# A change to a kernel

A Trainium2 kernel in raw Bass. Each change is traced through the code before it is run; then its result is given, and at the end why.

## The reference

~~~python
import numpy as np
import jax
import jax.numpy as jnp
def _softmax(x, axis=-1):
    return jax.nn.softmax(x, axis=axis)
def _gelu(x):
    return jax.nn.gelu(x, approximate=True)
def _silu(x):
    return jax.nn.silu(x)
def _sigmoid(x):
    return jax.nn.sigmoid(x)
def _layernorm(x, axis=-1, eps=1e-05):
    m = jnp.mean(x, axis=axis, keepdims=True)
    v = jnp.var(x, axis=axis, keepdims=True)
    return (x - m) / jnp.sqrt(v + eps)
def _scatter_add(tgt, idx, src, axis=0):
    return tgt.at[idx].add(src)
def _segment_sum(src, seg, n):
    return jax.ops.segment_sum(src, seg, n)
kernel_name = 'mk_adaln_d1_jaxref_r4_6dfda8'
def setup_inputs(seed: int=0):
    np.random.seed(seed)
    _w = jnp.asarray
    def _L0_attn_setup():
        import jax, jax.numpy as jnp
        import numpy as np
        N_HEADS = 16
        EMBED = 256
        HEAD = EMBED // N_HEADS
        key = jax.random.key(seed)
        k1, k2, k3, k4, k5 = jax.random.split(key, 5)
        x = jax.random.normal(k1, (2, 512, EMBED), dtype=jnp.float32)
        s_in = 1.0 / np.sqrt(EMBED)
        W_qkv = jax.random.uniform(k2, (3 * EMBED, EMBED), minval=-s_in, maxval=s_in, dtype=jnp.float32)
        b_qkv = jax.random.uniform(k3, (3 * EMBED,), minval=-s_in, maxval=s_in, dtype=jnp.float32)
        W_out = jax.random.uniform(k4, (EMBED, EMBED), minval=-s_in, maxval=s_in, dtype=jnp.float32)
        b_out = jax.random.uniform(k5, (EMBED,), minval=-s_in, maxval=s_in, dtype=jnp.float32)
        return {'x': x, 'W_qkv': W_qkv, 'b_qkv': b_qkv, 'W_out': W_out, 'b_out': b_out}
    _L0_attn_in = _L0_attn_setup()
    def _L0_ffn_setup():
        import jax, jax.numpy as jnp
        import numpy as np
        B, S, D, H = (8, 256, 256, 1024)
        E, R = (3, 8)
        SCALING = 1.0 / R
        def _mole(x, W, b, A, Bm, Rw):
            gates = jax.nn.softmax(jnp.einsum('bsd,de->bse', x, Rw), axis=-1)
            base = jnp.einsum('bsd,dh->bsh', x, W) + b
            z = jnp.einsum('bsd,edr->ebsr', x, A)
            zg = z * jnp.transpose(gates, (2, 0, 1))[..., None]
            lora = jnp.einsum('ebsr,erh->bsh', zg, Bm)
            return base + SCALING * lora
        key = jax.random.key(seed)
        ks = jax.random.split(key, 12)
        s = lambda k, shape, scale: jax.random.normal(k, shape, dtype=jnp.float32) * scale
        return {'x': s(ks[0], (B, S, D), 1.0), 'W1': s(ks[1], (D, H), D ** (-0.5)), 'b1': jnp.zeros((H,), jnp.float32), 'A1': s(ks[2], (E, D, R), D ** (-0.5)), 'B1': s(ks[3], (E, R, H), 0.0) + s(ks[4], (E, R, H), R ** (-0.5)), 'R1': s(ks[5], (D, E), D ** (-0.5)), 'W2': s(ks[6], (H, D), H ** (-0.5)), 'b2': jnp.zeros((D,), jnp.float32), 'A2': s(ks[7], (E, H, R), H ** (-0.5)), 'B2': s(ks[8], (E, R, D), R ** (-0.5)), 'R2': s(ks[9], (H, E), H ** (-0.5))}
    _L0_ffn_in = _L0_ffn_setup()
    _L0_c = _w((lambda *s: np.random.randn(*s).astype(np.float32) * 0.05)(2, 256))
    _L0_wmod = _w((lambda *s: np.random.randn(*s).astype(np.float32) * 0.05)(256, 6 * 256) * 256 ** (-0.5))
    _d = {'L0_attn_x': _L0_attn_in['x'], 'L0_attn_W_qkv': _L0_attn_in['W_qkv'], 'L0_attn_b_qkv': _L0_attn_in['b_qkv'], 'L0_attn_W_out': _L0_attn_in['W_out'], 'L0_attn_b_out': _L0_attn_in['b_out'], 'L0_ffn_W1': _L0_ffn_in['W1'], 'L0_ffn_b1': _L0_ffn_in['b1'], 'L0_ffn_A1': _L0_ffn_in['A1'], 'L0_ffn_B1': _L0_ffn_in['B1'], 'L0_ffn_R1': _L0_ffn_in['R1'], 'L0_ffn_W2': _L0_ffn_in['W2'], 'L0_ffn_b2': _L0_ffn_in['b2'], 'L0_ffn_A2': _L0_ffn_in['A2'], 'L0_ffn_B2': _L0_ffn_in['B2'], 'L0_ffn_R2': _L0_ffn_in['R2'], 'L0_c': _L0_c, 'L0_wmod': _L0_wmod}
    _x0 = _d['L0_attn_x']
    _d['L0_attn_x'] = jax.random.normal(jax.random.fold_in(jax.random.key(seed), 1), (2, 2048, 256), dtype=_x0.dtype)
    del _x0
    return _d
def reference(L0_attn_x, L0_attn_W_qkv, L0_attn_b_qkv, L0_attn_W_out, L0_attn_b_out, L0_ffn_W1, L0_ffn_b1, L0_ffn_A1, L0_ffn_B1, L0_ffn_R1, L0_ffn_W2, L0_ffn_b2, L0_ffn_A2, L0_ffn_B2, L0_ffn_R2, L0_c, L0_wmod):
    def _L0_attn_ref(x, W_qkv, b_qkv, W_out, b_out):
        import jax, jax.numpy as jnp
        import numpy as np
        N_HEADS = 16
        EMBED = 256
        HEAD = EMBED // N_HEADS
        n, seq_len, _ = x.shape
        qkv = x @ W_qkv.T + b_qkv
        q, k, v = jnp.split(qkv, 3, axis=2)
        def heads(t):
            return t.reshape(n, seq_len, N_HEADS, HEAD).transpose(0, 2, 1, 3)
        q, k, v = (heads(q), heads(k), heads(v))
        logits = jnp.einsum('bhqd,bhkd->bhqk', q, k) / jnp.sqrt(jnp.float32(HEAD))
        causal = jnp.tril(jnp.ones((seq_len, seq_len), dtype=bool))
        logits = jnp.where(causal[None, None], logits, -jnp.inf)
        attn = jax.nn.softmax(logits, axis=-1)
        o = jnp.einsum('bhqk,bhkd->bhqd', attn, v)
        o = o.transpose(0, 2, 1, 3).reshape(n, seq_len, EMBED)
        return o @ W_out.T + b_out
    def _L0_ffn_ref(x, W1, b1, A1, B1, R1, W2, b2, A2, B2, R2):
        import jax, jax.numpy as jnp
        import numpy as np
        B, S, D, H = (8, 256, 256, 1024)
        E, R = (3, 8)
        SCALING = 1.0 / R
        def _mole(x, W, b, A, Bm, Rw):
            gates = jax.nn.softmax(jnp.einsum('bsd,de->bse', x, Rw), axis=-1)
            base = jnp.einsum('bsd,dh->bsh', x, W) + b
            z = jnp.einsum('bsd,edr->ebsr', x, A)
            zg = z * jnp.transpose(gates, (2, 0, 1))[..., None]
            lora = jnp.einsum('ebsr,erh->bsh', zg, Bm)
            return base + SCALING * lora
        h = _mole(x, W1, b1, A1, B1, R1)
        h = jax.nn.relu(h)
        return _mole(h, W2, b2, A2, B2, R2)
    x = L0_attn_x
    mod = (_silu(L0_c) @ L0_wmod).reshape(L0_c.shape[0], 6, 1, -1)
    sa, ca, ga, sb, cb, gb = (mod[:, 0], mod[:, 1], mod[:, 2], mod[:, 3], mod[:, 4], mod[:, 5])
    ga = (2 * (ga >= 0) - 1) * jnp.maximum(jnp.abs(ga), 0.25)
    gb = (2 * (gb >= 0) - 1) * jnp.maximum(jnp.abs(gb), 0.25)
    h = _layernorm(x, axis=-1) * (1 + ca) + sa
    x = x + ga * _L0_attn_ref(h, L0_attn_W_qkv, L0_attn_b_qkv, L0_attn_W_out, L0_attn_b_out)
    h = _layernorm(x, axis=-1) * (1 + cb) + sb
    x = x + gb * _L0_ffn_ref(h, L0_ffn_W1, L0_ffn_b1, L0_ffn_A1, L0_ffn_B1, L0_ffn_R1, L0_ffn_W2, L0_ffn_b2, L0_ffn_A2, L0_ffn_B2, L0_ffn_R2)
    return x
_drawn_inputs = setup_inputs
def setup_inputs(seed=0):
    import zlib
    import numpy as np
    out = dict(_drawn_inputs(seed))
    spreads = {'L0_ffn_b1': (0.0, 0.469), 'L0_ffn_b2': (0.0, 1.518)}
    factors = {'L0_attn_W_qkv': 8.0,
     'L0_attn_b_qkv': 8.0,
     'L0_attn_W_out': 6.946,
     'L0_attn_b_out': 27.97,
     'L0_ffn_A1': 3.677,
     'L0_ffn_B1': 3.716,
     'L0_ffn_R1': 7.047,
     'L0_ffn_A2': 3.802,
     'L0_ffn_B2': 3.921,
     'L0_ffn_R2': 6.618}
    for name, (base, spread) in spreads.items():
        noise = np.random.default_rng([zlib.crc32(name.encode()), seed]).standard_normal(out[name].shape)
        drawn = base * np.exp(spread * noise) if base else spread * noise
        out[name] = jnp.asarray(drawn.astype(out[name].dtype))
    for name, factor in factors.items():
        out[name] = (out[name] * factor).astype(out[name].dtype)
    return out
~~~

## The kernel

This version passes the check below. Parts that the changes do not touch are left out, as marked.

~~~python
from contextlib import ExitStack
import concourse.bass as bass
from concourse import mybir
P = 128
F32 = mybir.dt.float32
BF16 = mybir.dt.bfloat16
ALU = mybir.AluOpType
ACT = mybir.ActivationFunctionType
AX = mybir.AxisListType.X
B, S, D = 2, 2048, 256
NH, HD = 16, 16
FF = 1024
E, R = 3, 8
ER = E * R
ZC = ER + E
KC, FC = D // P, FF // P
T = B * S
BLK = 512
TT = BLK // P
NPAIR = S // BLK // 2
EPS = 1e-5
NEG = -3.0e38
GH = 4
NG = B * NH // GH
NPART = 3
PR = NPART * HD
QK_ROWS = 6 * HD
ST_ROWS = QK_ROWS + NPART
NJ = S // BLK
# ... lines 30 to 35 stand in the diff
    units = []
    for J in range(NJ):
        for r in range(4):
            i = 4 * J + r
            for h in range(GH):
                for c in range(J):
                    units.append((J, i, h, 1, c, BLK, False))
            together = {0: 4, 1: 2, 2: 1, 3: 1}[r]
            for h in range(0, GH, together):
                units.append((J, i, h, together, J, (r + 1) * P, True))
    return units
# ... lines 47 to 68 stand in the diff
    qk_parts = nc.dram_tensor("qk_parts", [2, NH, PR, T], BF16, kind="Internal").ap()
    o_rows = nc.dram_tensor("o_rows", [NH, HD, T], F32, kind="Internal").ap()
    rden_rows = nc.dram_tensor("rden_rows", [NH, T], F32, kind="Internal").ap()
    with ExitStack() as whole:
        def sb(ctx, name, shape, dt=F32):
            return ctx.enter_context(nc.sbuf_tensor(name, shape, dt))
        def sem(name):
            return whole.enter_context(nc.semaphore(name))
        ps = whole.enter_context(nc.psum_tensor("ps", [P, 8, BLK], F32))
        w1_sb = sb(whole, "w1_sb", [P, KC, FF])
        ar1_sb = sb(whole, "ar1_sb", [P, KC, ZC])
        bl1_sb = sb(whole, "bl1_sb", [ER, FF])
        b1_sb = sb(whole, "b1_sb", [P, FC])
        woutg = sb(whole, "woutg", [P, B, KC, D])
        boutg = sb(whole, "boutg", [P, B, D])
        w2g = sb(whole, "w2g", [P, B, FC, D + ZC])
        bl2g = sb(whole, "bl2g", [ER, B, D])
        b2g = sb(whole, "b2g", [P, B, D])
        mod = sb(whole, "mod", [P, B, 4, KC])
# ... lines 88 to 94 stand in the diff
        wqkv_sb = sb(proj, "wqkv_sb", [P, KC, 3 * D])
        bq_sb = sb(proj, "bq_sb", [P, 2 * KC])
        bv_sb = sb(proj, "bv_sb", [P, D])
        w_loaded = sem("w_loaded")
        cols_done, rows_done = sem("cols_done"), sem("rows_done")
        exp_c, dve0, pool0, act0 = sem("exp_c"), sem("dve0"), sem("pool0"), sem("act0")
        with ExitStack() as tmp, nc.Block() as block:
            c_sb = sb(tmp, "c_sb", [P, KC, B])
# ... lines 103 to 106 left out
            zeros = sb(tmp, "zeros", [P, P])
# ... lines 108 to 131 left out
            def _(sp):
                for dst, src in loads:
                    sp.dma_start(dst, src).then_inc(w_loaded, 16)
            @block.gpsimd
            def _(pool):
                pool.memset(ones[:], 1.0).then_inc(pool0, 1)
                pool.memset(zeros[:], 0.0).then_inc(pool0, 1)
                pool.wait_ge(pool0, 2)
                for dst in (ident, ident_bf):
                    pool.affine_select(out=dst[:], in_=ones[:], compare_op=ALU.is_equal, fill=0.0, base=0,
# ... lines 142 to 149 stand in the diff
                act.activation(ec[:], c_sb[:], ACT.Exp, scale=-1.0).then_inc(exp_c, 1)
            @block.tensor
            def _(pe):
                pe.wait_ge(dve0, 3)
                for v, i in enumerate((1, 0, 4, 3)):
                    for m in range(KC):
                        for k in range(KC):
                            col = i * D + m * P
                            last = pe.matmul(ps[:, 0, (v * KC + m) * B:(v * KC + m + 1) * B],
                                             wmod_sb[:, k, col:col + P], silu[:, k, :],
                                             start=(k == 0), stop=(k == KC - 1))
                last.then_inc(cols_done, 1)
                pe.wait_ge(dve0, 3 + KC * B)
                for v, i in enumerate((2, 5)):
                    for b in range(B):
                        for k in range(KC):
                            last = pe.matmul(ps[:, 1 + v, b * D:(b + 1) * D], silu_wide[:, k, b, :],
                                             wmod_sb[:, k, i * D:(i + 1) * D],
                                             start=(k == 0), stop=(k == KC - 1))
                last.then_inc(rows_done, 1)
            @block.vector
            def _(dve):
# ... lines 172 to 180 left out
                dve.wait_ge(pool0, 2)
# ... lines 182 to 209 left out
        x_in = [sem(f"x_in{q}") for q in range(2)]
        var_done, std_done, xhat_done, xT_done, h_done = (
            sem(n) for n in ("var_done", "std_done", "xhat_done", "xT_done", "h_done"))
        qk_done, v_done, qk_out, v_out = sem("qk_done"), sem("v_done"), sem("qk_out"), sem("v_out")
        part1_done, part2_done, rest1_done, part3_done = (
            sem(n) for n in ("part1_done", "part2_done", "rest1_done", "part3_done"))
        parts_stored = [sem(f"parts_stored{q}") for q in range(2)]
        dve1 = sem("dve1")
        xb_in = x.rearrange("(n t p) d -> n p t d", t=TT, p=P)
        def layer_norm(dve, link, it, q, xs, stats, mv, rstd, xhat, var_done, std_done, xhat_done):
            for t in range(TT):
                last = dve.bn_stats(stats[:, t, :], xs[:, t, :])
                link(last, wait=(t == TT - 1))
# ... lines 223 to 228 left out
            for t in range(TT):
                last = dve.tensor_scalar(xhat[:, t, :], xs[:, t, :], mv[:, t, 0:1], rstd[:, t:t + 1],
                                         ALU.subtract, ALU.mult)
                if t < TT - 1:
                    link(last, wait=False)
            last.then_inc(xhat_done, 1)
        with ExitStack() as tmp, nc.Block() as block:
            xs = sb(tmp, "xs", [P, 2, TT, D])
# ... lines 237 to 239 left out
            eps = sb(tmp, "eps", [P, 1])
            xhat = sb(tmp, "xhat", [P, 2, TT, D])
            hT = sb(tmp, "hT", [P, 2, KC, BLK])
            qkf = sb(tmp, "qkf", [P, 2, 2 * KC, BLK])
            rest = sb(tmp, "rest", [P, 2, 2 * KC, BLK])
            parts = sb(tmp, "parts", [P, 2, NPART, 2 * KC, BLK], BF16)
# ... lines 246 to 267 stand in the diff
            def _(pe):
                with pe.Fori(0, B) as b:
                    with pe.Fori(0, NPAIR) as pr:
                        it = b * NPAIR + pr
                        for q in range(2):
                            pe.wait_ge(xhat_done, it * 2 + q + 1)
                            pe.wait_ge(v_out, it * 2)
                            for k in range(KC):
                                for t in range(TT):
                                    last = pe.transpose(ps[:, 2 * q + k, t * P:(t + 1) * P],
                                                        xhat[:, q, t, k * P:(k + 1) * P], ident[:])
                                last.then_inc(xT_done, 1)
                        for q in range(2):
                            pe.wait_ge(h_done, (it * 2 + q + 1) * KC)
                            for c in range(2 * KC):
# ... lines 283 to 286 left out
                                for k in range(KC):
                                    last = pe.matmul(ps[:, 4 + c, :], wqkv_sb[:, k, c * P:(c + 1) * P],
                                                     hT[:, q, k, :], start=(k == 0), stop=(k == KC - 1))
                                last.then_inc(qk_done, 1)
                            for t in range(TT):
                                for k in range(KC):
                                    last = pe.matmul(ps[:, 2 * q + t // 2, t % 2 * D:(t % 2 + 1) * D],
# ... lines 294 to 296 left out
                            last.then_inc(v_done, 1)
            @block.scalar
            def _(act):
                act.wait_ge(eps_set, 1)
                with act.Fori(0, B) as b:
                    with act.Fori(0, NPAIR) as pr:
# ... lines 303 to 306 left out
                        for q in range(2):
                            for k in range(KC):
# ... lines 309 to 311 left out
                                act.activation(hT[:, q, k, :], ps[:, 2 * q + k, :], ACT.Identity,
                                               bias=mod[:, bass.ds(b, 1), 1, k].rearrange("p o -> p o"),
                                               scale=mod[:, bass.ds(b, 1), 0, k]).then_inc(h_done, 1)
                        for q in range(2):
                            act.wait_ge(rest1_done, it * 2)
                            act.wait_ge(part1_done, it * 2)
                            for c in range(2 * KC):
                                act.wait_ge(qk_done, (it * 2 + q) * 2 * KC + c + 1)
                                act.activation(qkf[:, q, c, :], ps[:, 4 + c, :], ACT.Identity,
                                               bias=bq_sb[:, c:c + 1],
                                               scale=(HD ** -0.5 if c < KC else 1.0)).then_inc(qk_out, 1)
            @block.gpsimd
            def _(pool):
                with pool.Fori(0, B) as b:
                    with pool.Fori(0, NPAIR) as pr:
                        it = b * NPAIR + pr
                        for q in range(2):
                            pool.wait_ge(qk_out, (it * 2 + q + 1) * 2 * KC)
                            pool.wait_ge(parts_stored[q], it * 16 * NPART * 2 * KC)
                            alone(pool)
                            pool.tensor_copy(parts[:, q, 0], qkf[:, q]).then_inc(part1_done, 1)
                            pool.wait_ge(rest1_done, it * 2 + q + 1)
                            alone(pool)
                            pool.tensor_copy(parts[:, q, 1], rest[:, q]).then_inc(part2_done, 1)
            @block.vector
            def _(dve):
                dve.memset(eps[:], EPS).then_inc(eps_set, 1)
                per_it = 2 * (TT + TT - 1 + 1 + TT - 1)
                with dve.Fori(0, B) as b:
                    with dve.Fori(0, NPAIR) as pr:
# ... lines 342 to 348 left out
                        for q in range(2):
                            dve.wait_ge(x_in[q], (it + 1) * 16)
# ... lines 351 to 353 left out
                        for q in range(2):
                            dve.wait_ge(v_done, it * 2 + q + 1)
                            dve.tensor_tensor(
                                v_nat[:, bass.ds(it * (2 * TT) + q * TT, TT), :],
                                ps[:, 2 * q:2 * q + 2, :].rearrange("p a (t d) -> p (a t) d", t=2),
                                bv_sb[:].unsqueeze(1).broadcast_to((P, TT, D)), ALU.add).then_inc(v_out, 1)
                            dve.wait_ge(part1_done, it * 2 + q + 1)
                            dve.wait_ge(part2_done, it * 2)
                            dve.tensor_tensor(rest[:, q], qkf[:, q], parts[:, q, 0],
                                              ALU.subtract).then_inc(rest1_done, 1)
                            dve.wait_ge(part2_done, it * 2 + q + 1)
                            dve.tensor_tensor(parts[:, q, 2], rest[:, q], parts[:, q, 1],
                                              ALU.subtract).then_inc(part3_done, 1)
                        assert count[0] == per_it
        proj.close()
# ... lines 369 to 375 stand in the diff
        rden_stored, dve2 = sem("rden_stored"), sem("dve2")
        K_DMAS, Q_DMAS, O_DMAS = 3, 6, GH
        with ExitStack() as tmp, nc.Block() as block:
            kst = [sb(tmp, f"kst{q}", [P, NJ, GH, BLK], BF16) for q in range(2)]
            qst = [sb(tmp, f"qst{q}", [P, NJ, GH, BLK], BF16) for q in range(2)]
            vw = sb(tmp, "vw", [P, 2, S // P, GH, 2 * HD])
            prob = sb(tmp, "prob", [P, P_BUFS, GH, BLK])
            mx = sb(tmp, "mx", [P, GH, 4, NJ])
            negm = sb(tmp, "negm", [P, 2, GH * 4])
            mparts = sb(tmp, "mparts", [P, NPART, GH * 4], BF16)
            mT = sb(tmp, "mT", [NPART * GH * 4, NJ, P], BF16)
# ... lines 387 to 393 stand in the diff
                    src = qk_parts[0, bass.ds(hg * GH, GH), a * HD:(a + 1) * HD,
                                   c * S + J * BLK:c * S + (J + 1) * BLK].rearrange("h r t -> r h t")
                    sp.dma_start(qst[c][row * HD:(row + 1) * HD, J],
                                 src).then_inc(q_in[c][J], 16)
            def load_k(sp, g, hg, J):
                c = g % 2
                for row, n in ((0, 3), (3, 2), (5, 1)):
                    src = qk_parts[1, bass.ds(hg * GH, GH), 0:n * HD,
                                   c * S + J * BLK:c * S + (J + 1) * BLK].rearrange("h r t -> r h t")
                    sp.dma_start(kst[c][row * HD:(row + n) * HD, J],
                                 src).then_inc(k_in[c][J], 16)
            def sync_step(sp, s, c, hs, cur, nxt, far):
                nhs = hs + c
# ... lines 407 to 413 stand in the diff
                    if cur and far:
                        sp.wait_ge(st_done, s * 2 * NKT + 2 * (1 + max(n for n in range(NKT) if KT[n][0] == J)))
                        load_q(sp, c, hs + 1, J)
                    if cur and far and J == NJ - 1:
                        for j in range(NJ):
                            load_k(sp, c, hs + 1, j)
                    if cur:
                        sp.wait_ge(o_out, s * NJ + J + 1)
                        cols = slice(c * S + J * BLK, c * S + (J + 1) * BLK)
                        for h in range(GH):
# ... lines 424 to 427 left out
                            sp.dma_start(den[32 * J + 8 * h:32 * J + 8 * h + 8, c, :],
                                         o_sb[2 * HD * h + HD:2 * HD * h + HD + 1, J % 2, :]
                                         ).then_inc(den_in[J % 2], 16)
                    if cur and J == 1 and not (isinstance(s, int) and s == 0):
                        store_rden(sp, s - 1, 1 - c, hs - 1 + c)
            def store_rden(sp, s, c, hs):
                sp.wait_ge(rden_done, s + 1)
                for J in range(NJ):
                    sp.dma_start(rden_rows[bass.ds(hs * GH, GH), c * S + J * BLK:c * S + (J + 1) * BLK],
# ... lines 437 to 466 stand in the diff
                    skip = max(0, t - 4 * J) * P
                    width = BLK - skip
                    if n in FIRST_OF_J and pair == 0:
                        pe.wait_ge(m_in[c][J], loads(hs, NPART))
                    if not (isinstance(s, int) and s == 0 and u < 2):
                        pe.wait_ge(exp_done, s * 2 * NKT + u - 1)
# ... lines 473 to 486 stand in the diff
                        pe.wait_ge(o_out, s * NJ + J)
                    for h in range(GH):
                        last = pe.matmul(ps[32 * h:32 * h + 32, O_BANK, skip:BLK], vw[:, c, t, h, :],
                                         prob[:, n % P_BUFS, h, 0:BLK - skip],
                                         start=(t == 0), stop=(n in LAST_OF_J), tile_position=(0, 32 * h))
# ... lines 492 to 507 stand in the diff
                    act.wait_ge(pv_done, s * NKT + 1 + max(n for n in range(NKT) if KT[n][0] == J))
                    if J >= 2:
                        act.wait_ge(o_stored[J % 2], s * 32 * O_DMAS + 16 * O_DMAS)
                        act.wait_ge(den_in[J % 2], s * 32 * O_DMAS + 16 * O_DMAS)
                    elif not (isinstance(s, int) and s == 0):
                        act.wait_ge(o_stored[J % 2], s * 32 * O_DMAS)
                        act.wait_ge(den_in[J % 2], s * 32 * O_DMAS)
                    act.copy(o_sb[:, J % 2, :], ps[:, O_BANK, :]).then_inc(o_out, 1)
                for n in range(NKT):
                    J, t = KT[n]
                    width = BLK - max(0, t - 4 * J) * P
                    if not (isinstance(s, int) and s == 0 and n < P_BUFS):
                        act.wait_ge(pv_done, s * NKT + n - P_BUFS + 1)
                    for pair in range(2):
                        act.wait_ge(st_done, s * 2 * NKT + 2 * n + pair + 1)
                        act.activation(prob[:, n % P_BUFS, 2 * pair:2 * pair + 2, 0:width],
                                       ps[:, 2 * pair:2 * pair + 2, 0:width], ACT.Exp).then_inc(exp_done, 1)
# ... lines 525 to 527 left out
            def vector_step(dve, s, c, hs, cur, nxt):
                g = s + 1
                count = [0]
                per_s = 4 * NJ
                def link(ins):
                    count[0] += 1
                    ins.then_inc(dve2, 1)
                    dve.wait_ge(dve2, g * per_s + count[0])
                def make_parts(J):
# ... lines 537 to 570 stand in the diff
                    dve.wait_ge(den_in[q], (s + 1) * 32 * O_DMAS)
                dve.wait_ge(rden_stored, s * 16 * NJ)
                dve.reciprocal(rden[:, c, :], den[:, c, :]).then_inc(rden_done, 1)
            def loads(hs, dmas):
                return (hs + 1) * 16 * dmas
            def over_steps(eng, step):
                step(0, 0, 0, True)
                with eng.Fori(0, (NG - 2) // 2) as k:
                    step(k * 2 + 1, 1, k, True)
                    step(k * 2 + 2, 0, k + 1, True)
                step(NG - 1, 1, NG // 2 - 1, False)
            @block.sync
            def _(sp):
# ... lines 584 to 598 left out
                sp.wait_ge(rden_stored, 16 * NJ * NG)
                for q in range(2):
                    sp.wait_ge(o_stored[q], 16 * O_DMAS * NJ // 2 * NG)
# ... lines 602 to 609 left out
            def _(dve):
                vector_step(dve, -1, 1, -1, False, True)
                over_steps(dve, lambda s, c, hs, nxt: vector_step(dve, s, c, hs, True, nxt))
                invert(dve, NG - 2, 0)
                invert(dve, NG - 1, 1)
            @block.gpsimd
            def _(pool):
                for q in range(2):
# ... lines 618 to 636 stand in the diff
                 "f1_done", "f1_out", "f2_done", "z2_sub", "z2_exp", "zg2_done", "zg2_turned",
                 "zg2_copied", "y_psum", "y_done", "dve3")
        (o_norm, p_done, x1_done, xbias_done, x1b_done, var2, std2, xhat2, xT2,
         h2_done, z1_done, z1_sub, z1_exp, zg1_done, zg1_turned, zg1_copied,
         f1_done, f1_out, f2_done, z2_sub, z2_exp, zg2_done, zg2_turned,
         zg2_copied, y_psum, y_done, dve3) = (sem("f_" + n) for n in names)
        o_in = [sem(f"o_in{q}") for q in range(2)]
        x2_in = [sem(f"x2_in{q}") for q in range(2)]
        y_stored = [sem(f"y_stored{q}") for q in range(2)]
        out_b = out.rearrange("(n t p) d -> n p t d", t=TT, p=P)
        o_feat = o_rows.rearrange("h r t -> (h r) t")
        with ExitStack() as tmp, nc.Block() as block:
            xs = sb(tmp, "xs2", [P, 2, TT, D])
            o_raw = sb(tmp, "o_raw", [P, 2, KC, BLK])
            rd = sb(tmp, "rd", [P, 2, KC, BLK])
# ... lines 652 to 665 left out
            zgT = sb(tmp, "zgT", [ER, 2, BLK])
            T_BANK, H_BANK, Z_BANK, G_BANK = 2, 4, 6, 7
            def turn(pe, it, q, ready, turned, free, free_count):
                pe.wait_ge(ready, it * 2 + q + 1)
                pe.wait_ge(free, free_count)
                for t in range(TT):
                    last = pe.transpose(ps[0:ER, G_BANK, t * P:(t + 1) * P], zg[:, q, t, :], ident[:])
# ... lines 673 to 695 stand in the diff
            def _(pool):
                with pool.Fori(0, B) as b:
                    with pool.Fori(0, NPAIR) as pr:
                        it = b * NPAIR + pr
                        for q in range(2):
                            pool.wait_ge(x2_in[q], (it + 1) * 16)
                            alone(pool)
# ... lines 703 to 705 left out
                        for q in range(2):
                            pool.wait_ge(x1_done, it * 2 + q + 1)
                            pool.wait_ge(y_done, it * 2)
# ... lines 709 to 713 left out
            def _(pe):
                with pe.Fori(0, B) as b:
                    with pe.Fori(0, NPAIR) as pr:
                        it = b * NPAIR + pr
                        for q in range(2):
                            pe.wait_ge(o_norm, it * 2 + q + 1)
                            pe.wait_ge(y_done, it * 2)
                            if q == 1:
                                pe.wait_ge(x1_done, it * 2 + 1)
                            for t in range(TT):
                                for k in range(KC):
                                    last = pe.matmul(ps[:, t // 2, t % 2 * D:(t % 2 + 1) * D],
# ... lines 726 to 728 left out
                            last.then_inc(p_done, 1)
                        for q in range(2):
# ... lines 731 to 733 left out
                            for k in range(KC):
                                for t in range(TT):
                                    last = pe.transpose(ps[:, T_BANK + k, t * P:(t + 1) * P],
                                                        xhat[:, q, t, k * P:(k + 1) * P], ident[:])
                                last.then_inc(xT2, 1)
                        for q in range(2):
# ... lines 740 to 742 left out
                            for t in range(TT):
                                for k in range(KC):
                                    last = pe.matmul(ps[:, Z_BANK, t * 32:t * 32 + ZC],
                                                     hT[:, q, k, t * P:(t + 1) * P], ar1_sb[:, k, :],
                                                     start=(k == 0), stop=(k == KC - 1))
                            last.then_inc(z1_done, 1)
# ... lines 749 to 751 left out
                        for q in range(2):
# ... lines 753 to 763 left out
                            if q == 1:
                                pe.wait_ge(y_done, it * 2 + 1)
                            pe.wait_ge(f1_out, (it * 2 + q + 1) * FC)
                            for t in range(TT):
                                for m in range(FC):
                                    last = pe.matmul(ps[:, t, 0:D + ZC], hid[:, m, t * P:(t + 1) * P],
                                                     w2g[:, bass.ds(b, 1), m, :].rearrange("p o d -> p (o d)"),
                                                     start=(m == 0), stop=(m == FC - 1))
                            last.then_inc(f2_done, 1)
# ... lines 773 to 776 left out
                            for t in range(TT):
                                last = pe.matmul(ps[:, t, 0:D], zgT[:, q, t * P:(t + 1) * P],
                                                 bl2g[:, bass.ds(b, 1), :].rearrange("p o d -> p (o d)"),
                                                 start=False, stop=True, skip_group_check=True)
                            last.then_inc(y_psum, 1)
            @block.scalar
            def _(act):
                with act.Fori(0, B) as b:
                    with act.Fori(0, NPAIR) as pr:
# ... lines 786 to 789 left out
                        for q in range(2):
                            for k in range(KC):
# ... lines 792 to 794 left out
                                act.activation(hT[:, q, k, :], ps[:, T_BANK + k, :], ACT.Identity,
                                               bias=mod[:, bass.ds(b, 1), 3, k],
                                               scale=mod[:, bass.ds(b, 1), 2, k]).then_inc(h2_done, 1)
# ... lines 798 to 870 left out
def kernel(**inputs):
# ... lines 872 to 887 left out
    for name in _NAMES:
        arr = np.ascontiguousarray(laid[name])
        arrays[f"in_{name}"] = arr
        args.append(nc.dram_tensor(f"in_{name}", arr.shape, mybir.dt.from_np(arr.dtype), kind="ExternalInput").ap())
    args.append(nc.dram_tensor("out", (T, D), F32, kind="ExternalOutput").ap())
# ... lines 893 to 895 left out
~~~

## The check

Each version is built for the chip and then run in the instruction-level simulator with its race detector on. The run must end, and the outputs must be finite and agree with the reference within bounds. A version can fail by a data race, a semaphore race, a deadlock, NaN or inf, wrong values, a read of memory that it has not written, or a refusal by the build. The simulator fills memory that was never written with NaN and refuses most reads of bytes that still belong to an earlier tile.

## Change 1, to the kernel above

~~~diff
--- before.py
+++ after.py
@@ -30,6 +30,8 @@
 KT = [(J, t) for J in range(NJ) for t in range(4 * (J + 1))]
 NKT = len(KT)
 ST_BUFS, P_BUFS = 2, 4
+CUTS = [n for n, (J, t) in enumerate(KT) if t >= 4 * J]
+N_CUT = len(CUTS)
 LAST_OF_J = {n: KT[n][0] for n in range(NKT) if n + 1 == NKT or KT[n + 1][0] != KT[n][0]}
 FIRST_OF_J = {n: KT[n][0] for n in range(NKT) if KT[n][1] == 0}
 def max_units():
@@ -47,22 +49,28 @@
 MU = max_units()
 NMU = len(MU)
 LAST_MU = {w: MU[w][0] for w in range(NMU) if w + 1 == NMU or MU[w + 1][0] != MU[w][0]}
-T_LAG, COPY_LAG = 3, 5
-def tensor_slots():
+S_BUFS = 3
+T_LAG = 3
+def max_events():
     events = []
     for w in range(NMU):
-        events.append(("mm", w))
+        events.append(("logits", w))
         if w - T_LAG in LAST_MU:
-            events.append(("tr", LAST_MU[w - T_LAG]))
-    events.append(("tr", NJ - 1))
+            events.append(("turn", LAST_MU[w - T_LAG]))
+    return events + [("turn", NJ - 1)]
+EV = max_events()
+NEV = len(EV)
+assert NEV % S_BUFS == 0
+SLOTS_OF_TILE = 3
+def event_slots():
     slots, done = [], 0
-    for u in range(2 * NKT):
-        want = min(len(events), max(0, (u - 1) * len(events) // (2 * NKT - 5)))
-        slots.append(events[done:want])
-        done = max(done, want)
-    slots[-1] = slots[-1] + events[done:]
+    for u in range(SLOTS_OF_TILE * NKT):
+        want = min(NEV, max(0, (u - 3) * NEV // (SLOTS_OF_TILE * NKT - 7)))
+        slots.append(range(done, want))
+        done = want
+    slots[-1] = range(slots[-1].start, NEV)
     return slots
-SLOTS = tensor_slots()
+SLOTS = event_slots()
 def alone(eng):
     eng.nop(nofuse=True)
 def build_program(nc, x, cT, wmod, wqkvT, bqkv, bv, woutT, bout, w1, b1, ar1, bl1, w2, b2, ar2, bl2, out):
@@ -88,7 +96,6 @@
         ident = sb(whole, "ident", [P, P])
         ident_bf = sb(whole, "ident_bf", [P, P], BF16)
         mask_q = sb(whole, "mask_q", [P, P], BF16)
-        mask_k = sb(whole, "mask_k", [P, P], BF16)
         v_scope = whole.enter_context(ExitStack())
         v_nat = sb(v_scope, "v_nat", [P, T // P, D])
         proj = ExitStack()
@@ -142,8 +149,6 @@
                                        pattern=[[-1, P]], channel_multiplier=1).then_inc(pool0, 1)
                 pool.affine_select(out=mask_q[:], in_=zeros[:], compare_op=ALU.is_ge, fill=NEG, base=0,
                                    pattern=[[-1, P]], channel_multiplier=1).then_inc(pool0, 1)
-                pool.affine_select(out=mask_k[:], in_=zeros[:], compare_op=ALU.is_ge, fill=NEG, base=0,
-                                   pattern=[[1, P]], channel_multiplier=-1).then_inc(pool0, 1)
             @block.scalar
             def _(act):
                 act.wait_ge(w_loaded, 16 * len(loads))
@@ -246,22 +251,26 @@
             eps_set = sem("eps_set")
             @block.sync
             def _(sp):
-                with sp.Fori(0, B) as b:
-                    with sp.Fori(0, NPAIR) as pr:
-                        it = b * NPAIR + pr
-                        for q in range(2):
+                def load(it):
+                    for q in range(2):
+                        if not isinstance(it, int):
                             sp.wait_ge(xhat_done, it * 2)
-                            sp.dma_start(xs[:, q], xb_in[it * 2 + q]).then_inc(x_in[q], 16)
-                        for q in range(2):
-                            sp.wait_ge(part1_done, it * 2 + q + 1)
-                            sp.wait_ge(part2_done, it * 2 + q + 1)
-                            sp.wait_ge(part3_done, it * 2 + q + 1)
-                            for c in range(2 * KC):
-                                for a in range(NPART):
-                                    dst = qk_parts[c // KC, (c % KC) * 8:(c % KC) * 8 + 8,
-                                                   a * HD:(a + 1) * HD,
-                                                   bass.ds(it * (2 * BLK) + q * BLK, BLK)]
-                                    sp.dma_start(dst, parts[:, q, a, c, :]).then_inc(parts_stored[q], 16)
+                        sp.dma_start(xs[:, q], xb_in[it * 2 + q]).then_inc(x_in[q], 16)
+                def store(it):
+                    for q in range(2):
+                        sp.wait_ge(part1_done, it * 2 + q + 1)
+                        sp.wait_ge(part2_done, it * 2 + q + 1)
+                        sp.wait_ge(part3_done, it * 2 + q + 1)
+                        for c in range(2 * KC):
+                            for a in range(NPART):
+                                dst = qk_parts[c // KC, (c % KC) * 8:(c % KC) * 8 + 8, a * HD:(a + 1) * HD,
+                                               bass.ds(it * (2 * BLK) + q * BLK, BLK)]
+                                sp.dma_start(dst, parts[:, q, a, c, :]).then_inc(parts_stored[q], 16)
+                load(0)
+                with sp.Fori(1, B * NPAIR) as it:
+                    load(it)
+                    store(it - 1)
+                store(B * NPAIR - 1)
                 for q in range(2):
                     sp.wait_ge(parts_stored[q], 16 * NPART * 2 * KC * B * NPAIR)
             @block.tensor
@@ -369,7 +378,7 @@
         k_in, q_in, m_in = ([[sem(f"{n}_in{c}{J}") for J in range(NJ)] for c in range(2)] for n in "kqm")
         st_done, exp_done, pv_done, max_mm, max_red = (
             sem(n) for n in ("st_done", "exp_done", "pv_done", "max_mm", "max_red"))
-        m_parts, m_turned, m_copied = sem("m_parts"), sem("m_turned"), sem("m_copied")
+        m_parts, cut_done = sem("m_parts"), sem("cut_done")
         o_out, v_wide, rden_done, ones_set = sem("o_out"), sem("v_wide"), sem("rden_done"), sem("ones_set")
         o_stored = [sem(f"o_stored{q}") for q in range(2)]
         den_in = [sem(f"den_in{q}") for q in range(2)]
@@ -387,7 +396,7 @@
             o_sb = sb(tmp, "o_sb", [P, 2, BLK])
             den = sb(tmp, "den", [P, 2, 64])
             rden = sb(tmp, "rden", [P, 2, 64])
-            S_BANK, O_BANK, M_BANK = 4, 6, 7
+            S_BANK, O_BANK = 4, 7
             def load_q(sp, g, hg, J):
                 c = g % 2
                 for row, a in enumerate((0, 0, 0, 1, 1, 2)):
@@ -407,7 +416,7 @@
                 nc_ = 1 - c
                 for J in range(NJ):
                     if nxt:
-                        sp.wait_ge(m_copied, (s + 1) * NJ + J + 1)
+                        sp.wait_ge(max_red, (s + 1) * NEV + EV.index(("turn", J)) + 1)
                         for a in range(NPART):
                             sp.dma_start(qst[nc_][QK_ROWS + a:QK_ROWS + a + 1, J],
                                          mT[a * 16:(a + 1) * 16, J, :]).then_inc(m_in[nc_][J], 16)
@@ -437,30 +446,32 @@
                                  rden[32 * J:32 * J + 32, c, :]).then_inc(rden_stored, 16)
             def tensor_step(pe, s, c, hs, cur, nxt):
                 g, q, k = s + 1, qst[1 - c], kst[1 - c]
-                def max_mm_unit(w):
+                def event(e):
+                    kind, w = EV[e]
+                    bank = S_BANK + e % S_BUFS
+                    if not (isinstance(g, int) and g == 0 and e < S_BUFS):
+                        pe.wait_ge(max_red, g * NEV + e - S_BUFS + 1)
+                    if kind == "turn":
+                        pe.wait_ge(m_parts, g * NJ + w + 1)
+                        alone(pe)
+                        pe.transpose(ps[0:NPART * 16, bank, 0:P // 2].bitcast(BF16),
+                                     mparts[:].rearrange("p a x -> p (a x)"), ident_bf[:]).then_inc(max_mm, 1)
+                        return
                     J, i, h0, nh, cb, width, diagonal = MU[w]
                     if w == 0 or MU[w - 1][0] != J:
                         pe.wait_ge(q_in[1 - c][J], loads(hs + c, Q_DMAS))
                         pe.wait_ge(k_in[1 - c][J], loads(hs + c, K_DMAS))
-                    if not (isinstance(g, int) and g == 0 and w < 2):
-                        pe.wait_ge(max_red, g * NMU + w - 1)
                     for h in range(nh):
-                        at = ps[:, S_BANK + w % 2, h * width:(h + 1) * width]
+                        at = ps[:, bank, h * width:(h + 1) * width]
                         last = pe.matmul(at, q[0:QK_ROWS, J, h0 + h, i % 4 * P:(i % 4 + 1) * P],
-                                         k[0:QK_ROWS, cb, h0 + h, 0:width],
-                                         start=True, stop=not diagonal)
+                                         k[0:QK_ROWS, cb, h0 + h, 0:width], start=True, stop=not diagonal)
                         if diagonal:
                             last = pe.matmul(at[:, width - P:width], ident_bf[:], mask_q[:],
                                              start=False, stop=True)
                     last.then_inc(max_mm, 1)
-                def turn_maxima(J):
-                    pe.wait_ge(m_parts, g * NJ + J + 1)
-                    alone(pe)
-                    pe.transpose(ps[0:NPART * 16, M_BANK, 0:P // 2].bitcast(BF16),
-                                 mparts[:].rearrange("p a x -> p (a x)"), ident_bf[:]).then_inc(m_turned, 1)
                 def maxima(slot):
-                    for kind, n in SLOTS[slot]:
-                        max_mm_unit(n) if kind == "mm" else turn_maxima(n)
+                    for e in SLOTS[slot]:
+                        event(e)
                 def logits(n, pair):
                     J, t = KT[n]
                     u = 2 * n + pair
@@ -473,14 +484,14 @@
                     for h in range(2 * pair, 2 * pair + 2):
                         last = pe.matmul(ps[:, h, 0:width], kst[c][0:ST_ROWS, t // 4, h, t % 4 * P:(t % 4 + 1) * P],
                                          qst[c][0:ST_ROWS, J, h, skip:BLK],
-                                         start=True, stop=(t < 4 * J))
-                        if t >= 4 * J:
-                            last = pe.matmul(ps[:, h, 0:P], ident_bf[:], mask_k[:], start=False, stop=True)
+                                         start=True, stop=True)
                     last.then_inc(st_done, 1)
                 def values(n):
                     J, t = KT[n]
                     skip = max(0, t - 4 * J) * P
                     pe.wait_ge(exp_done, s * 2 * NKT + 2 * n + 2)
+                    if t >= 4 * J:
+                        pe.wait_ge(cut_done, s * N_CUT + CUTS.index(n) + 1)
                     if n == 0:
                         pe.wait_ge(v_wide, s + 1)
                     if n in FIRST_OF_J and not (isinstance(s, int) and s == 0 and J == 0):
@@ -492,16 +503,20 @@
                     last.then_inc(pv_done, 1)
                 if not cur:
                     pe.wait_ge(ones_set, 2)
-                    for slot in range(2 * NKT):
-                        maxima(slot)
+                    for e in range(NEV):
+                        event(e)
                     return
                 for n in range(NKT):
-                    for pair in range(2):
-                        logits(n, pair)
-                        if nxt:
-                            maxima(2 * n + pair)
+                    logits(n, 0)
+                    if nxt:
+                        maxima(SLOTS_OF_TILE * n)
                     if n >= 1:
                         values(n - 1)
+                    if nxt:
+                        maxima(SLOTS_OF_TILE * n + 1)
+                    logits(n, 1)
+                    if nxt:
+                        maxima(SLOTS_OF_TILE * n + 2)
                 values(NKT - 1)
             def scalar_step(act, s, c):
                 def copy_out(J):
@@ -537,34 +552,33 @@
                     m = negm[:, 0, :]
                     link(dve.tensor_reduce(m.rearrange("p (h i) -> p h i", i=4), mx[:, :, :, 0:J + 1],
                                            AX, ALU.max, negate=True))
-                    if not (isinstance(g, int) and g == 0 and J == 0):
-                        dve.wait_ge(m_turned, g * NJ + J)
                     link(dve.tensor_copy(mparts[:, 0, :], m))
                     link(dve.tensor_tensor(negm[:, 1, :], m, mparts[:, 0, :], ALU.subtract))
                     link(dve.tensor_copy(mparts[:, 1, :], negm[:, 1, :]))
                     dve.tensor_tensor(mparts[:, 2, :], negm[:, 1, :], mparts[:, 1, :],
                                       ALU.subtract).then_inc(m_parts, 1)
-                def copy_parts(J):
-                    dve.wait_ge(m_turned, g * NJ + J + 1)
+                def copy_parts(J, bank):
                     if not (isinstance(g, int) and g == 0):
                         dve.wait_ge(m_in[c][J], loads(hs, NPART))
-                    dve.tensor_copy(mT[:, J, :], ps[0:NPART * 16, M_BANK, 0:P // 2].bitcast(BF16)
-                                    ).then_inc(m_copied, 1)
+                    dve.tensor_copy(mT[:, J, :], ps[0:NPART * 16, bank, 0:P // 2].bitcast(BF16)
+                                    ).then_inc(max_red, 1)
                 if nxt:
-                    for w in range(NMU):
+                    for e in range(NEV):
+                        kind, w = EV[e]
+                        bank = S_BANK + e % S_BUFS
+                        dve.wait_ge(max_mm, g * NEV + e + 1)
+                        if kind == "turn":
+                            copy_parts(w, bank)
+                            continue
                         J, i, h0, nh, cb, width, _ = MU[w]
-                        dve.wait_ge(max_mm, g * NMU + w + 1)
                         dve.tensor_reduce(mx[:, h0:h0 + nh, i % 4, cb],
-                                          ps[:, S_BANK + w % 2, 0:nh * width]
-                                          .rearrange("p (h x) -> p h x", h=nh), AX, ALU.max).then_inc(max_red, 1)
+                                          ps[:, bank, 0:nh * width].rearrange("p (h x) -> p h x", h=nh),
+                                          AX, ALU.max).then_inc(max_red, 1)
                         if w in LAST_MU:
-                            dve.wait_ge(max_red, g * NMU + w + 1)
+                            dve.wait_ge(max_red, g * NEV + e + 1)
                             make_parts(LAST_MU[w])
-                        if w - COPY_LAG in LAST_MU:
-                            copy_parts(LAST_MU[w - COPY_LAG])
                         if w == NMU // 2 and not (isinstance(s, int) and s <= 0):
                             invert(dve, s - 1, 1 - c)
-                    copy_parts(NJ - 1)
                     assert count[0] == per_s
             def invert(dve, s, c):
                 for q in range(2):
@@ -618,19 +632,25 @@
                     pool.memset(kst[q][QK_ROWS:ST_ROWS], 1.0).then_inc(ones_set, 1)
                 pool.wait_ge(ones_set, 2)
                 pool.memset(vw[:, :, :, :, HD:].rearrange("p c t h d -> p (c t h) d"), 1.0).then_inc(pool0, 1)
-                pool.wait_ge(pool0, 7)
-                def widen(s, c, hs, nxt):
+                pool.wait_ge(pool0, 6)
+                def widen(s, c, hs):
                     if not (isinstance(s, int) and s < 2):
                         pool.wait_ge(pv_done, (s - 1) * NKT)
                     nt = S // P
                     pool.tensor_copy(vw[:, c, :, :, 0:HD],
                                      v_nat[:, c * nt:(c + 1) * nt, bass.ds(hs * (GH * HD), GH * HD)]
                                      .rearrange("p t (h d) -> p t h d", d=HD)).then_inc(v_wide, 1)
-                widen(0, 0, 0, True)
-                widen(1, 1, 0, True)
-                with pool.Fori(0, (NG - 2) // 2) as k:
-                    widen(k * 2 + 2, 0, k + 1, True)
-                    widen(k * 2 + 3, 1, k + 1, True)
+                def pool_step(s, c, hs, nxt):
+                    for m, n in enumerate(CUTS):
+                        pool.wait_ge(exp_done, s * 2 * NKT + 2 * n + 2)
+                        alone(pool)
+                        block_ = prob[:, n % P_BUFS, :, 0:P]
+                        pool.affine_select(out=block_, in_=block_, compare_op=ALU.is_ge, fill=0.0, base=0,
+                                           pattern=[[0, GH], [1, P]], channel_multiplier=-1).then_inc(cut_done, 1)
+                        if m == 3 and nxt:
+                            widen(s + 1, 1 - c, hs + c)
+                widen(0, 0, 0)
+                over_steps(pool, pool_step)
         v_scope.close()
         names = ("o_norm", "p_done", "x1_done", "xbias_done", "x1b_done", "var2", "std2", "xhat2", "xT2",
                  "h2_done", "z1_done", "z1_sub", "z1_exp", "zg1_done", "zg1_turned", "zg1_copied",
@@ -673,23 +693,28 @@
                 last.then_inc(turned, 1)
             @block.sync
             def _(sp):
-                with sp.Fori(0, B) as b:
-                    with sp.Fori(0, NPAIR) as pr:
-                        it = b * NPAIR + pr
-                        for q in range(2):
-                            n = it * 2 + q
-                            sp.wait_ge(o_norm, it * 2)
-                            for k in range(KC):
-                                sp.dma_start(o_raw[:, q, k, :],
-                                             o_feat[k * P:(k + 1) * P, bass.ds(n * BLK, BLK)]).then_inc(o_in[q], 16)
-                                sp.dma_start(rd[:, q, k, :],
-                                             rden_rows[k * 8:(k + 1) * 8, bass.ds(n * BLK, BLK)].unsqueeze(1)
-                                             .broadcast_to((8, HD, BLK))).then_inc(o_in[q], 16)
+                def load(it):
+                    for q in range(2):
+                        n = it * 2 + q
+                        if not isinstance(it, int):
+                            sp.wait_ge(p_done, it * 2)
                             sp.wait_ge(x1_done, it * 2)
-                            sp.dma_start(xs[:, q], xb_in[n]).then_inc(x2_in[q], 16)
-                        for q in range(2):
-                            sp.wait_ge(y_done, it * 2 + q + 1)
-                            sp.dma_start(out_b[it * 2 + q], y[:, q]).then_inc(y_stored[q], 16)
+                        for k in range(KC):
+                            sp.dma_start(o_raw[:, q, k, :],
+                                         o_feat[k * P:(k + 1) * P, bass.ds(n * BLK, BLK)]).then_inc(o_in[q], 16)
+                            sp.dma_start(rd[:, q, k, :],
+                                         rden_rows[k * 8:(k + 1) * 8, bass.ds(n * BLK, BLK)].unsqueeze(1)
+                                         .broadcast_to((8, HD, BLK))).then_inc(o_in[q], 16)
+                        sp.dma_start(xs[:, q], xb_in[n]).then_inc(x2_in[q], 16)
+                def store(it):
+                    for q in range(2):
+                        sp.wait_ge(y_done, it * 2 + q + 1)
+                        sp.dma_start(out_b[it * 2 + q], y[:, q]).then_inc(y_stored[q], 16)
+                load(0)
+                with sp.Fori(1, B * NPAIR) as it:
+                    load(it)
+                    store(it - 1)
+                store(B * NPAIR - 1)
                 for q in range(2):
                     sp.wait_ge(y_stored[q], 16 * B * NPAIR)
             @block.gpsimd
~~~

### Trace

1. Hunks in order.
 - Constants: `CUTS`, `N_CUT`, event list `EV`, `S_BUFS = 3`, `SLOTS` over `3 * NKT`.
 - `mask_k` and its `affine_select` go.
 - First sync block: `load`/`store` split, stores one trip later.
 - `m_turned`, `m_copied` go; `cut_done` is new. `O_BANK` 6 to 7; maxima banks are 4, 5, 6.
 - Sync waits `max_red` for the turned maxima.
 - `event(e)` joins logits and transposes in one bank ring.
 - `logits` drops the causal mask matmul; `values` waits `cut_done`; the PE order is interleaved.
 - Vector loop runs over `EV`; `copy_parts` takes a bank.
 - Pool: `pool0` target 7 to 6; `pool_step` zeroes the diagonal corner of `prob`; `widen` moves inside.
 - Last block: `load`/`store` split, `o_norm` wait becomes `p_done`.

2. Counts. Units per J are 16J + 1 + 2 + 4 + 4, so 11, 27, 43, 59, giving `NMU` = 140. `LAST_MU` holds w = 10, 37, 80, 139. Turns follow w = 13, 40, 83 and the end, at events 14, 42, 86, 143. `NEV` = 144, divisible by 3, so the assert holds and bank phase persists across steps. `NKT` = 40, so there are 120 slots. Slot 0 gives negative, clamped to 0. Slot 60 gives 57·144//113 = 72. Slot 119 gives 147, clamped to 144. Each event is issued once.

3. Can a bank of the ring be overwritten early? Event e waits `max_red` ≥ g·144 + e − 2, so event e − 3 has been reduced or copied. Event 3 needs 1; event 143 needs 141; at g = 1, e = 0 needs 142, and event 141 is that bank's last user. Both `tensor_reduce` and `copy_parts` increment `max_red` once. Banks 4 to 6 avoid logits banks 0 to 3 and `O_BANK` 7. The transpose fills 48 partitions by 256 bytes, bf16 both sides, and the next matmul has `start=True`.

4. Was the removed `m_turned` wait needed for `mparts`? `make_parts(1)` runs after event 38, whose wait `max_mm` ≥ 39 covers the turn at 14. For J = 3, event 142 follows the turn at 86. At the next g, event 10 follows the turn at 143. Turn 3 needs `m_parts` from event 142, which precedes it, so no cycle forms. `mT` keeps its `m_in` wait; sync waits counts 15, 43, 87, 144, each reached at that copy.

5. Pool counts: `ones`, `zeros`, two identities, `mask_q` make 5; the `vw` memset makes 6, matching. `widen(s + 1, 1 - c, hs + c)` yields (1,1,0) at s = 0 and (2,0,1) at s = 1. It waits `pv_done` ≥ s·40, the end of the step that last read that half of `vw`. For s = 0 that half is fresh. `v_wide` reaches s + 2 before the next step needs it.

6. `prob` ordering. ACT writes after `pv_done` n − 3; pool waits `exp_done` 2n + 2; `values(n)` waits both that and the cut count. The cut keeps x − p ≥ 0, which is query ≥ key, the same expression as removed `mask_k`, over `prob[..., 0:P]` after `skip`. The denominator uses the ones in `vw`, so it also sees cut values. Operands are in SBUF, legal for GpSimd.

7. PE order: `logits(n,0)`, `values(n−1)`, `logits(n,1)`. `values(n−1)` needs exps through 2n, produced from logits already issued. A first tile of J needs `o_out`, whose place in the ACT loop is partly left out (525-527). A placement after the new tile's exps closes: its `pv_done` was issued before `logits(n,1)`. The printed lines show no cycle.

8. Sync pipelining. First block, it = 1: `load(1)` waits `xhat_done` ≥ 2, then `store(0)`. Normalising trip 0 does not need its own store. In the last block `load(it)` now precedes the `y_done` wait. Could `xs` still be read? It still waits `x1_done` ≥ 2·it for both halves, and `o_raw` waits the later `p_done`. Whether any omitted line reads `xs` after `x1_done` cannot be seen; the wait names that as the release point.

9. Numerical range of the unmasked exponent. Previously −3e38 was added before Exp, so forbidden entries became 0. Now Exp sees logit(q,k) − m(q) for k > q, but `mask_q` still restricts m(q) to k ≤ q. Is the difference bounded? For query 0, m is logit(0,0) only, while keys 1 to 127 go through Exp in tile 0.
 - Sizes: `W_qkv` is uniform ±1/16 times 8, so ±0.5, variance 1/12. A normalised row of 256 gives q and k entries variance about 21.3. A logit over 16 dims, divided by 4, has standard deviation about 21.
 - The largest of 127 forbidden logits is near 2.6·21 = 55, and logit(0,0) spreads by 21. fp32 exp overflows past about 88.7, or 4.2 deviations; the gap averages 2.6 with spread 1.1. That is some 7% per head at average |q|, about 19% where |q| is a fifth larger.
 - With 32 batch-head pairs at query 0, about two or three such rows are expected, plus a few from query 1. Later diagonal tiles have many allowed keys and are safer.

10. What follows an overflow? `act.activation(prob..., ACT.Exp)` writes inf in SBUF. The Trainium skill says Exp of +Inf is +Inf and a large argument takes a high saturation result; it does not give that value for a finite argument. `affine_select` with `fill=0.0` replaces the corner before PE reads it, so final outputs would likely be finite. The inf nonetheless arises on the way, in an instruction's result.

11. Weighing. Ring, counts, `cut_done` and pool hand-offs close. The exposed point is `start=True, stop=True` in `logits` without the mask, feeding Exp with a maximum taken only over allowed keys. These inputs very probably overflow it in the first rows. The forecast is inf on the way; the residual chance of passing is that such an intermediate is tolerated because the select discards it.

Verdict before the run: it produces NaN or inf (chance of passing: 40 in 100).

### Result

The version produced NaN or inf.

~~~text
NonfiniteError: dt.float32@ps_set:[[4096, 128], [1, 1024]]_acted has 162 nonfinite elements, 0.12359619140625%
~~~

## Trying a fix

Step 9 found it. In the message, 128 by 1024 is one Exp over two heads at `width` 512; 162 of 131072 results are the 0.1236 %. A repair must let the subtracted maximum also bound forbidden logits; a finite `mask_q` fill does, with no return of `mask_k`.

~~~diff
--- before.py
+++ after.py
@@ -148,5 +148,5 @@
                     pool.affine_select(out=dst[:], in_=ones[:], compare_op=ALU.is_equal, fill=0.0, base=0,
                                        pattern=[[-1, P]], channel_multiplier=1).then_inc(pool0, 1)
-                pool.affine_select(out=mask_q[:], in_=zeros[:], compare_op=ALU.is_ge, fill=NEG, base=0,
+                pool.affine_select(out=mask_q[:], in_=zeros[:], compare_op=ALU.is_ge, fill=-80.0, base=0,
                                    pattern=[[-1, P]], channel_multiplier=1).then_inc(pool0, 1)
             @block.scalar
~~~

The maximum becomes the larger of the allowed maximum and the forbidden maximum less 80, so no exponent exceeds about 80, below 88.7, and Pool still zeroes the corner. -80 is exact in bf16; counts and space stay. A row whose gap passes 80 is scaled down alike in numerator and denominator; only gaps near 160 would underflow. The count of 162 is larger than step 9 suggests, so a second source stays possible. Chance of passing: 77 in 100.

The patched version produced NaN or inf.

~~~text
NonfiniteError: rden has 8 nonfinite elements, 0.390625%
~~~

### A second try, on top of the first

The first cause stands, but its patch fell short. The Exp message is gone; 8 of 2048 is 0.390625 %, and 2048 is the 32 by 64 slice of `rden` that `store_rden` sends. With the fill at -80, a row whose forbidden logit exceeds its allowed maximum by G carries allowed exponents of at most 80 - G. Likely G passes about 167 in 8 rows, so `den` falls to zero or too near it and `dve.reciprocal` gives inf; step 9 put the gaps too low. No finite fill serves both ends. The maximum must be hard again, and the logits of diagonal tiles bounded before Exp. Allowed ones are at most zero but for rounding, so ScalarE can form exp(min(x, 0)) as Relu of -x, then Exp of its negative, leaving the mask off TensorE.

~~~diff
--- before.py
+++ after.py
@@ -148,5 +148,5 @@
                     pool.affine_select(out=dst[:], in_=ones[:], compare_op=ALU.is_equal, fill=0.0, base=0,
                                        pattern=[[-1, P]], channel_multiplier=1).then_inc(pool0, 1)
-                pool.affine_select(out=mask_q[:], in_=zeros[:], compare_op=ALU.is_ge, fill=-80.0, base=0,
+                pool.affine_select(out=mask_q[:], in_=zeros[:], compare_op=ALU.is_ge, fill=NEG, base=0,
                                    pattern=[[-1, P]], channel_multiplier=1).then_inc(pool0, 1)
             @block.scalar
@@ -379,5 +379,5 @@
         st_done, exp_done, pv_done, max_mm, max_red = (
             sem(n) for n in ("st_done", "exp_done", "pv_done", "max_mm", "max_red"))
-        m_parts, cut_done = sem("m_parts"), sem("cut_done")
+        m_parts, cut_done, clamp_done = sem("m_parts"), sem("cut_done"), sem("clamp_done")
         o_out, v_wide, rden_done, ones_set = sem("o_out"), sem("v_wide"), sem("rden_done"), sem("ones_set")
         o_stored = [sem(f"o_stored{q}") for q in range(2)]
@@ -536,6 +536,12 @@
                     for pair in range(2):
                         act.wait_ge(st_done, s * 2 * NKT + 2 * n + pair + 1)
-                        act.activation(prob[:, n % P_BUFS, 2 * pair:2 * pair + 2, 0:width],
-                                       ps[:, 2 * pair:2 * pair + 2, 0:width], ACT.Exp).then_inc(exp_done, 1)
+                        weights = prob[:, n % P_BUFS, 2 * pair:2 * pair + 2, 0:width]
+                        raw = ps[:, 2 * pair:2 * pair + 2, 0:width]
+                        if t < 4 * J:
+                            act.activation(weights, raw, ACT.Exp).then_inc(exp_done, 1)
+                        else:
+                            act.activation(weights, raw, ACT.Relu, scale=-1.0).then_inc(clamp_done, 1)
+                            act.wait_ge(clamp_done, s * 2 * N_CUT + 2 * CUTS.index(n) + pair + 1)
+                            act.activation(weights, weights, ACT.Exp, scale=-1.0).then_inc(exp_done, 1)
                     if n >= 1 and n - 1 in LAST_OF_J:
                         copy_out(LAST_OF_J[n - 1])
~~~

Diagonal exponents cannot exceed zero, and the hard maximum leaves each denominator near one or above. `clamp_done` rises twice per cut tile, 2·`N_CUT` per step, matching its wait, and orders Relu before the in-place Exp. `exp_done` still counts one per pair, and Pool still cuts afterwards. One semaphore is added where the change removed a net one. The remaining risk is a fault behind the overflow, such as a race in later hunks. Chance of passing: 80 in 100.

The patched version passed the check.

The run confirms that the hard maximum, with the exponent bounded at zero before Exp, removes both nonfinite results; the patched version was not run on a chip. It cures the fault and keeps the mask off TensorE, but each diagonal pair now takes two ScalarE activations with a wait between.

"A repair must let the subtracted maximum also bound forbidden logits" is false: this patch keeps the hard maximum. "No finite fill serves both ends" is untested beyond -80.

## Why change 1 failed

The rule comes from the first message: the check refuses a nonfinite result of an activation, even where a later instruction overwrites it. The second message counts the 2048 elements that a DMA sends, not the 128 by 64 that `dve.reciprocal` writes, so the messages do not show that every instruction's result is tested. Before the change the `mask_k` matmul protected these lines: Exp saw about -3e38 and gave 0.

On a chip (not run) the code has `values` wait for the cut, and the select overwrites exactly those entries, so the output is likely unharmed.

The trace in hindsight. Step 9 decided it, and step 10 rightly placed the inf before the select. Step 9's sizes were likely too low: the message shows 162 elements in one instruction, and at most 127 keys are forbidden per query and head in a tile, so at least two such columns are in it. The first try's nonfinite `rden` also points to gaps near 168.

Step 7 rested on a left-out placement of `copy_out`, which the second try's diff prints where step 7 assumed it, and step 8 on left-out readers of `xs`. The patched version keeps the three-bank ring, the PE order, both load/store splits, the Pool cut and the moved `widen`, so its pass shows no fault in them together in the simulator; no run tested one of them alone.

To carry over. When a causal mask moves from before Exp to after it, check whether the subtracted maximum also covers the masked entries. If it does not, estimate their largest excess against fp32's limit of about 88.7, because this checker tests the activation's own result. If the maximum is widened to cover them, check that the allowed weights do not underflow.
